# A change to a kernel

A Trainium2 kernel in Tile. Each change is traced through the code before it is run; then its result is given, and at the end why.

## The inputs

The reference program's inputs, by name, type and shape:

~~~text
x: float32 [16, 1024, 128]
adj: float32 [16, 1024, 1024]
nodemask: int32 [16, 1024]
L0_gnn_W_self_w: float32 [128, 128]
L0_gnn_W_self_b: float32 [128]
L0_gnn_W_nb_w: float32 [128, 128]
L0_gnn_W_nb_b: float32 [128]
L0_gnn_A1_w: float32 [256, 128]
L0_gnn_A1_b: float32 [128]
L0_gnn_A2_w: float32 [128, 1]
L0_gnn_A2_b: float32 [1]
L1_gnn_Wr1: float32 [128, 128]
L1_gnn_Wx1: float32 [128, 128]
L1_gnn_b1: float32 [128]
L1_gnn_g1: float32 [128]
L1_gnn_be1: float32 [128]
L1_gnn_Wr2: float32 [128, 128]
L1_gnn_Wx2: float32 [128, 128]
L1_gnn_b2: float32 [128]
L1_gnn_g2: float32 [128]
L1_gnn_be2: float32 [128]
L1_gnn_Wr3: float32 [128, 128]
L1_gnn_Wx3: float32 [128, 128]
L1_gnn_b3: float32 [128]
L1_gnn_g3: float32 [128]
L1_gnn_be3: float32 [128]
L1_gnn_Wl: float32 [384, 128]
L1_gnn_bl: float32 [128]
L2_gnn_W: float32 [128, 128]
L2_gnn_b: float32 [128]
L3_gnn_B: float32 [128, 128]
~~~

## The kernel

This version passes the check below. Parts that the changes do not touch are left out, as marked.

~~~python
from contextlib import ExitStack
import numpy as np
import concourse.bass as bass
import concourse.tile as tile
from concourse import mybir
from concourse._compat import with_exitstack
from concourse.masks import make_identity
F32 = mybir.dt.float32
F32R = mybir.dt.float32r
BF16 = mybir.dt.bfloat16
F16 = mybir.dt.float16
I32 = mybir.dt.int32
# ... lines 13 to 16 left out
PSUM = bass.MemoryType.PSUM
DRAM = bass.MemoryType.DRAM
B, N, F = 16, 1024, 128
P = 128
T = N // P
LN_EPS = 1e-5
# ... lines 23 to 30 left out
class Consts:
    pass
def load_consts(nc, cp, t):
# ... lines 34 to 38 left out
    c.mhalf = cp.tile([P, T], F32, name="mhalf")
    nc.gpsimd.memset(c.mhalf, -0.5)
    c.half = cp.tile([P, T], F32, name="half")
    nc.gpsimd.memset(c.half, 0.5)
    return c
def layernorm_tail(nc, small, c, z, mv, out):
    ve = small.tile([P, T], F32, name="ve")
    nc.gpsimd.tensor_tensor(ve, mv[:, :, 1], c.eps, ALU.add)
    rstd = small.tile([P, T], F32, name="rstd")
    nc.gpsimd.tensor_tensor(rstd, ve, c.mhalf, ALU.pow)
    for it in range(T):
        nc.vector.tensor_scalar(
            out[:, it, :], z[:, it, :], mv[:, it, 0:1], rstd[:, it : it + 1],
            op0=ALU.subtract, op1=ALU.mult,
        )
def row_stats(nc, small, z, mv, n=P):
    st = small.tile([P, 6], F32, name="st")
    nc.vector.bn_stats(st[:n], z)
    nc.vector.bn_aggr(mv, st[:n])
def load_mask(nc, cp, t):
    mask_i = cp.tile([P, B * T], I32, name="mask_i")
    nc.sync.dma_start(mask_i, t["mask_rows"])
    mf = cp.tile([P, B * T], F32, name="mf")
    nc.vector.tensor_copy(mf, mask_i)
    return mf
NG, W, C = 10, 104, 128
NP = NG * W
E = W + 1
LAST = N - (NG - 1) * W
BANDS = NG // 2
UNITS = NG + 1
CHUNKS = ((0, 4), (4, 8), (8, 11))
# ... lines 71 to 85 stand in the diff
    i = np.arange(P)
    same = i[:, None] == i[None, :]
    upper = i[:, None] < i[None, :]
    rank = np.zeros((P, E), np.float16)
    rank[:W, :W] = upper[:W, :W] + EDGE * same[:W, :W]
    rank[:W, W] = 1
    arrays["k_rank"] = rank
    offs = np.zeros((P, P), np.float16)
    offs[:W] = upper[:W]
    arrays["k_offs"] = offs
    step = (same.astype(np.float16) - (i[:, None] == i[None, :] + 1)).astype(np.float16)
    step[:, W:] = 0
    arrays["k_step"] = step
    arrays["k_slot"] = np.ascontiguousarray(np.broadcast_to(i, (P, P)).astype(np.float16))
# ... lines 100 to 105 stand in the diff
    ep = ctx.enter_context(tc.tile_pool(name="t_e", bufs=1))
    cp = ctx.enter_context(tc.tile_pool(name="t_c", bufs=1))
    lp = ctx.enter_context(tc.tile_pool(name="t_l", bufs=2))
    sm = ctx.enter_context(tc.tile_pool(name="t_s", bufs=4))
    ps_w = ctx.enter_context(tc.tile_pool(name="t_pw", bufs=2, space=PSUM))
    ps_g = ctx.enter_context(tc.tile_pool(name="t_pg", bufs=3, space=PSUM))
    ps_a = ctx.enter_context(tc.tile_pool(name="t_pa", bufs=1, space=PSUM))
    def load(name, shape, dtype=F16):
        w = (cp if name == "k_id" else ep).tile(shape, dtype, name=name)
        nc.sync.dma_start(w, t[name])
        return w
    MT = [ep.tile([P, NG, (NG - 1) * W + P], F16, name=f"mask{i}") for i in range(2)]
    for m in MT:
        nc.gpsimd.memset(m[:W, :, N:], 0.0)
        nc.gpsimd.memset(m[64:W, NG - 1, :N], 0.0)
    QS = [ep.tile([P, UNITS, C], F16, name=f"qs{i}") for i in range(2)]
    for q in QS:
        nc.gpsimd.memset(q[:W, :, W:], 0.0)
    k_rank = load("k_rank", [P, E])
    k_offs = load("k_offs", [P, P])
    k_step = load("k_step", [P, P])
    k_slot = load("k_slot", [P, C])
    k_slot_edge = load("k_slot_edge", [P, C], F32)
    k_id_col = load("k_id_col", [P, 1])
    w_all = ep.tile([P, 4 * F], F32, name="w_all")
# ... lines 131 to 137 stand in the diff
    k_id = load("k_id", [P, W])
    w_a2 = cp.tile([P, F], F32, name="w_a2")
    nc.sync.dma_start(w_a2, row_broadcast(t["L0_gnn_A2_w"], F))
    with tc.tile_pool(name="t_w", bufs=1) as wp:
        def weight(name, src, shape=[P, F]):
            w = wp.tile(shape, F32, name=name)
            nc.sync.dma_start(w, src)
            return w
        wsT = weight("wsT", t["wsT"])
        wnT = weight("wnT", t["wnT"])
        a1_i = weight("a1_i", t["L0_gnn_A1_w"][0:F, :])
        a1_j = weight("a1_j", t["L0_gnn_A1_w"][F : 2 * F, :])
        nc.sync.dma_start(w_all[:, :F], t["L0_gnn_W_nb_w"])
        nc.sync.dma_start(w_all[:, 3 * F :], t["L0_gnn_W_self_w"])
        pw = ps_w.tile([P, 512], F32, name="pw")
        nc.tensor.matmul(pw[:, :F], wsT, a1_i, start=True, stop=True)
        nc.tensor.matmul(pw[:, F : 2 * F], wnT, a1_j, start=True, stop=True)
        nc.scalar.copy(w_all[:, F : 3 * F], pw[:, : 2 * F])
# ... lines 156 to 158 left out
        nc.vector.tensor_copy(bs_all, bs.to_broadcast([P, P]))
        bn_all = wp.tile([P, P], F32, name="bn_all", tag="wnT")
        nc.vector.tensor_copy(bn_all, bn.to_broadcast([P, P]))
# ... lines 162 to 164 left out
        pw = ps_w.tile([P, 512], F32, name="pw")
        nc.tensor.matmul(pw[:, :F], bs_all, a1_i, start=True, stop=False)
        nc.tensor.matmul(pw[:, :F], bn_all, a1_j, start=False, stop=True)
        bias = wp.tile([P, 2, F], F32, name="bias")
        nc.vector.tensor_tensor(bias[:, 0, :], pw[:, :F], a1_b, ALU.add)
        nc.vector.tensor_tensor(bias[:, 1, :], row_s, row_n, ALU.add)
        rows = wp.tile([P, 2, F], F32, name="rows")
        part = wp.tile([P, 2, F], BF16, name="part")
        for k in range(3):
            nc.vector.tensor_copy(part, bias)
            nc.vector.tensor_tensor(bias, bias, part, ALU.subtract)
            if k == 0:
                nc.vector.tensor_scalar(rows, part, c.ident[:, 0:1], None, op0=ALU.mult)
            else:
                nc.vector.scalar_tensor_tensor(
                    rows, part, c.ident[:, k : k + 1], rows, op0=ALU.mult, op1=ALU.add
                )
        nc.vector.tensor_copy(bias3, rows)
    self_edge = cp.tile([P, B, NG], F32, name="self_edge")
    nc.sync.dma_start(self_edge, t["adj_diag"])
    nc.vector.tensor_scalar(self_edge, self_edge, 0.0, None, op0=ALU.is_gt)
    OWN = [ep.tile([P, NG, 2, F + 1], F32, name=f"own{i}") for i in range(2)]
    seen_one_way = cp.tile([P, B * BANDS, 2], F32, name="seen_one_way")
    seen_total = cp.tile([P, B], F32, name="seen_total")
    seen_score = cp.tile([P, B], F32, name="seen_score")
    seen_self = cp.tile([P, B * NG], F32, name="seen_self")
    seen_z = cp.tile([P, B * NG], F32, name="seen_z")
    for s in (seen_one_way, seen_total, seen_score, seen_self):
        nc.vector.memset(s, 0.0)
    nc.vector.memset(seen_z, 1.0)
    S = {}
    PA = [ps_a.tile([P, 512], F32, name=f"pa{k}") for k in range(3)]
    G3, OVER = 3 * (F + 1), 512 - 3 * (F + 1)
    def sums_of(s):
        if s < NG - 1:
# ... lines 200 to 519 stand in the diff
HALF = B // 2
def pattern_constants(arrays):
    i = np.arange(P)
    less = (i[:, None] < i[None, :]).astype(np.float16)
    same = (i[:, None] == i[None, :]).astype(np.float16)
    arrays["q_less"] = less
    arrays["q_slot"] = less - np.float16(1)
    arrays["q_same"] = same
    run = np.ones((P, N), np.float16)
    run[:, :P] = less + same * np.float16(1 + EDGE)
    arrays["q_run"] = run
    node = np.arange(1, N + 1).astype(np.float16)
    arrays["q_node"] = np.ascontiguousarray(np.broadcast_to(node.reshape(T, P).T[:, :, None], (P, T, P)))
    arrays["q_one_up"] = np.ascontiguousarray(np.broadcast_to(node[:P], (P, P)))
def rolling(tasks, most, lag):
    todo, active, ended = list(tasks), [], set()
    while todo or active:
        for task in list(todo):
            name, kind, steps, after = task
            same = [a for a in active if a[1] == kind]
            if len(same) < most[kind] and (not same or same[-1][3] >= lag) and ended.issuperset(after):
                active.append([name, kind, steps, 0])
                todo.remove(task)
        for a in list(active):
            try:
                next(a[2])
                a[3] += 1
            except StopIteration:
                active.remove(a)
                ended.add(a[0])
@with_exitstack
def phase_pattern(ctx, tc, t, c, mask_d, slots_d, x1_d, keep, flags):
# ... lines 552 to 555 left out
    wp = ctx.enter_context(tc.tile_pool(name="q_w", bufs=2))
    sm = ctx.enter_context(tc.tile_pool(name="q_s", bufs=4))
    lp = ctx.enter_context(tc.tile_pool(name="q_l", bufs=1))
    ps_s = ctx.enter_context(tc.tile_pool(name="q_ps", bufs=4, space=PSUM))
    ps_b = ctx.enter_context(tc.tile_pool(name="q_pb", bufs=2, space=PSUM))
    def load(name, shape, dtype=F16):
        w = kp.tile(shape, dtype, name=name)
        nc.sync.dma_start(w, t[name])
        return w
# ... lines 565 to 567 left out
    run = load("q_run", [P, N])
# ... lines 569 to 579 left out
    base = cp.tile([P, B, T, P], F16, name="base")
    RB = cp.tile([P, B, P], F16, name="rb")
    V = cp.tile([P, B, P], F32, name="v_all")
# ... lines 583 to 596 left out
    def slots(k, chosen, upto):
# ... lines 598 to 602 left out
        oh = wp.tile([P, T, P], F16, name="oh", bufs=3)
# ... lines 604 to 608 left out
    def nodes(k, oh, pc):
# ... lines 610 to 612 left out
        first = float(k % B * N)
# ... lines 614 to 616 left out
    def inner(k0, k1):
        k = slice(k0, k1)
        at = sm.tile([P, k1 - k0], F32, name="at")
# ... lines 620 to 629 left out
    def find(b):
# ... lines 631 to 659 left out
        for last in range(2):
# ... lines 661 to 671 left out
        oh = slots(b, cand, upto)
# ... lines 673 to 689 left out
        pg = ps_b.tile([P, T, P], F32, name="pg", tag="pb")
# ... lines 691 to 711 left out
        junk = sm.tile([P, P], BF16, name="junk_e", bufs=2)
# ... lines 713 to 719 left out
        pb = ps_b.tile([P, T, P], F32, name="pt", tag="pb")
# ... lines 721 to 736 left out
        def wide(name, dtype=F16):
# ... lines 738 to 767 left out
        nc.vector.scalar_tensor_tensor(up, rb, EDGE, rm, op0=ALU.is_ge, op1=ALU.is_gt)
        w1, w2 = tiny("w1"), tiny("w2")
        nc.vector.tensor_scalar(w1, h, EDGE, None, op0=ALU.add)
        nc.vector.scalar_tensor_tensor(w2, h, 2.0, big, op0=ALU.mult, op1=ALU.mult)
        nc.vector.tensor_scalar(w2, w2, EDGE, None, op0=ALU.add)
        py = ps_b.tile(shape, F32, name="py", tag="pb")
# ... lines 774 to 778 left out
        nc.vector.scalar_tensor_tensor(low, py, EDGE, y1, op0=ALU.is_ge, op1=ALU.mult)
# ... lines 780 to 789 left out
        own = wide("own")
# ... lines 791 to 804 left out
        pt = ps_b.tile(shape, F32, name="pt", tag="pb")
# ... lines 806 to 822 left out
        nc.scalar.activation(e1, pb, AF.Sign, bias=below[:, b : b + 1], scale=-1.0)
# ... lines 824 to 837 left out
        oh = slots(B + b, lone, upto)
# ... lines 839 to 873 left out
def phase_conv(ctx, tc, t, c, x1_d, x1T_d, slots_d, keep, uT_d):
    nc = tc.nc
    wp = ctx.enter_context(tc.tile_pool(name="b_w", bufs=2))
    cp = ctx.enter_context(tc.tile_pool(name="b_c", bufs=1))
    small = ctx.enter_context(tc.tile_pool(name="b_s", bufs=4))
    ps_q = ctx.enter_context(tc.tile_pool(name="b_pq", bufs=3, space=PSUM))
    ps_t = ctx.enter_context(tc.tile_pool(name="b_pt", bufs=2, space=PSUM))
    SETS = B + 4
    ORDER = [s for g in range(4) for s in (4 * g, 4 * g + 1, B + g, 4 * g + 2, 4 * g + 3)]
# ... lines 883 to 897 left out
        part = wp.tile([P, F], BF16, name="part", bufs=1)
# ... lines 899 to 912 left out
        shift = wp.tile([P, P], F32, name="shift", bufs=1)
        nc.vector.tensor_copy(shift, bn[:, 1:2].to_broadcast([P, P]))
        pt = ps_t.tile([P, 4, P], F32, name="pt")
# ... lines 916 to 918 left out
        pt = ps_t.tile([P, 4, P], F32, name="pt")
# ... lines 920 to 928 left out
    for layer in (1, 2, 3):
# ... lines 930 to 932 left out
        bias = wp.tile([P, F], F32, name="bias")
# ... lines 934 to 943 left out
        bias = spread(bias, "rows")
        if layer == 1:
            bias_u = bias
        H, Q, R, S, U = {}, {}, {}, {}, {}
# ... lines 948 to 963 left out
                    pt = ps_t.tile([P, 4, P], F32, name="pt")
# ... lines 965 to 969 left out
            pq = Q[i] = ps_q.tile([P, T, F], F32, name="pq")
# ... lines 971 to 980 left out
                    pt = ps_t.tile([P, 4, P], F32, name="pt")
# ... lines 982 to 1030 left out
                pt = ps_t.tile([P, 4, P], F32, name="pt")
# ... lines 1032 to 1053 left out
        mv = small.tile([P, 2], F32, name="mv")
# ... lines 1055 to 1064 left out
        sc = small.tile([P, 2], F32, name="sc")
# ... lines 1066 to 1090 left out
def phase_end(ctx, tc, t, c, x1_d, keep, uT_d, ys, out, flags):
# ... lines 1092 to 1094 left out
    wp = ctx.enter_context(tc.tile_pool(name="e_w", bufs=2))
    small = ctx.enter_context(tc.tile_pool(name="e_s", bufs=4))
    ps_p = ctx.enter_context(tc.tile_pool(name="e_pp", bufs=3, space=PSUM))
    ps_g = ctx.enter_context(tc.tile_pool(name="e_pg", bufs=3, space=PSUM))
    ps_t = ctx.enter_context(tc.tile_pool(name="e_pt", bufs=2, space=PSUM))
    S = {}
    def load(b):
        s = S[b] = Consts()
        s.x = wp.tile([P, T, F], F32, name="x", bufs=3)
        nc.sync.dma_start(s.x, x1_d[b].rearrange("(t p) f -> p t f", p=P))
        s.h = []
        for l in range(3):
            hT = wp.tile([P, N], F32, name=f"h{l}")
            nc.sync.dma_start(hT, uT_d[l][b])
            s.h.append(hT)
# ... lines 1110 to 1131 left out
            s.mv = small.tile([P, T, 2], F32, name="mv")
            s.rstd = small.tile([P, T], F32, name="rstd")
# ... lines 1134 to 1136 left out
        ve = small.tile([P, 4], F32, name="ve")
# ... lines 1138 to 1163 left out
            s.xT = wp.tile([P, N], F32, name="xT")
        pt = ps_t.tile([P, 4, P], F32, name="pt")
# ... lines 1166 to 1188 left out
        pg = ps_g.tile([P, F + 1], F32, name="pg")
# ... lines 1190 to 1197 left out
        pg = neighbours(b, it, vals[b % 2], F + 1)
# ... lines 1199 to 1217 left out
        pg = neighbours(b, it, s.v, F)
# ... lines 1219 to 1227 left out
            shift = small.tile([P, 4], F32, name="shift")
# ... lines 1229 to 1231 left out
    def store(b, half):
        s, y = S[b], ys[b % 2]
        for j in range(4):
            it = half * 4 + j
            nc.scalar.activation(
                y[:, it, :], s.x[:, it, :], AF.Identity, scale=s.rstd[:, it : it + 1],
                bias=s.shift[half][:, j : j + 1],
            )
        if half:
            nc.sync.dma_start(out[b].rearrange("(t p) f -> p t f", p=P), y)
    def negative(b, jt):
        junk = wp.tile([P, N], BF16, name="neg", bufs=1)
# ... lines 1244 to 1248 left out
    for half in range(2):
# ... lines 1250 to 1254 left out
    for half in range(2):
        turn(0, half)
    for half in range(2):
# ... lines 1258 to 1312 left out
    lp = ctx.enter_context(tc.tile_pool(name="a_l", bufs=2))
# ... lines 1314 to 1316 left out
    def load(name, src, shape):
        w = cp.tile(shape, F32, name=name)
        nc.sync.dma_start(w, src)
        return w
# ... lines 1321 to 1345 left out
        xT = lp.tile([P, N], F32, name="xT", bufs=1)
# ... lines 1347 to 1352 left out
        for w, bias, w2, bias2, to in (
            (w_self, b_self, a1_i, a1_b, d.aT), (w_nb, b_nb, a1_j, None, d.cT)
        ):
# ... lines 1356 to 1381 left out
        d.mv = lp.tile([P, T, 2], F32, name="mv_rows")
# ... lines 1383 to 1390 left out
        nc.vector.tensor_reduce(nmax, sc, AX.X, ALU.max, negate=True)
# ... lines 1392 to 1394 left out
        nc.scalar.activation(e, sc, AF.Exp, bias=nmax, accum_out=total)
# ... lines 1396 to 1399 left out
        for half in range(2):
# ... lines 1401 to 1425 left out
        xT1 = lp.tile([P, T, P], F32, name="x1T", tag="eT")
        for half in range(2):
# ... lines 1428 to 1433 left out
    for _ in prepare(0):
# ... lines 1435 to 1450 left out
            sc = ps_sc.tile([P, N], F32, name="sc")
# ... lines 1452 to 1473 left out
        for _ in g:
# ... lines 1475 to 1482 left out
    def load(name, src, shape):
        w = cp.tile(shape, F32, name=name)
        nc.sync.dma_start(w, src)
        return w
# ... lines 1487 to 1501 left out
    S = {}
    def build_rows(k, r0):
        if r0 == 0:
            S[k] = dp.tile([P, P, P], U8, name="S")
        ld = dp.tile([P, AC, P], F32, name="adj_seg")
# ... lines 1507 to 1514 left out
        ld = dp.tile([P, CH, P], U8, name="rt_seg")
# ... lines 1516 to 1539 left out
                    pt = ps_d.tile([P, 8, P], BF16, name="pt")
# ... lines 1541 to 1590 left out
    for _ in dilation():
# ... lines 1592 to 1600 left out
    ps_g = ctx.enter_context(tc.tile_pool(name="b_pg", bufs=4, space=PSUM))
# ... lines 1602 to 1614 left out
        bias = wp.tile([P, F], F32, name="bias")
# ... lines 1616 to 1619 left out
                pt = ps_t.tile([P, 4, P], F32, name="pt")
# ... lines 1621 to 1662 left out
                pg = ps_g.tile([P, F + 1], F32, name="pg")
# ... lines 1664 to 1675 left out
                junk = small.tile([P, F], F32, name="junk", bufs=2)
# ... lines 1677 to 1689 left out
        mv = small.tile([P, 2], F32, name="mv")
# ... lines 1691 to 1694 left out
        sc = small.tile([P, 2], F32, name="sc")
# ... lines 1696 to 1708 left out
    ps_g = ctx.enter_context(tc.tile_pool(name="c_pg", bufs=4, space=PSUM))
# ... lines 1710 to 1727 left out
        xT = wp.tile([P, N], F32, name="xT")
        for half in range(2):
            pt = ps_t.tile([P, 4, P], F32, name="pt")
# ... lines 1731 to 1734 left out
    S = {}
# ... lines 1736 to 1751 left out
        mv = small.tile([P, T, 2], F32, name="mv")
# ... lines 1753 to 1768 left out
        xT = turned(s.x)
# ... lines 1770 to 1775 left out
        mv = small.tile([P, T, 2], F32, name="mv")
        for it in range(T):
            pg = ps_g.tile([P, F + 1], F32, name="pg")
# ... lines 1779 to 1794 left out
        xT = turned(s.x)
# ... lines 1796 to 1800 left out
        mv = small.tile([P, T, 2], F32, name="mv")
        for it in range(T):
            pg = ps_g.tile([P, F + 1], F32, name="pg")
# ... lines 1804 to 1841 left out
    x1_d = [dram.tile([N, F], F32, name=f"x1_d{b}") for b in range(B)]
    x1T_d = dram.tile([B, F, N], F32, name="x1T_d")
    mask_d = dram.tile([B, N, N], F16, name="mask_d")
# ... lines 1845 to 1847 left out
    keep.index = cp.tile([P, 2 * B], I32, name="keep_index")
# ... lines 1849 to 1886 left out
    arrays = {k: np.ascontiguousarray(v) for k, v in inputs.items()}
# ... lines 1888 to 1918 left out
~~~

## The check

Each version is built for the chip and then run in the instruction-level simulator with its race detector on. The run must end, and the outputs must be finite and agree with the reference within bounds. A version can fail by a data race, a semaphore race, a deadlock, NaN or inf, wrong values, a read of memory that it has not written, or a refusal by the build. The simulator fills memory that was never written with NaN and refuses most reads of bytes that still belong to an earlier tile. Tile gives a tile its slot at its first write; tiles of one tag take their slots in the order in which the code first writes them, while other ready work may be reordered; a deadlock over slots is found when the kernel is built. The race detector takes semaphore waits and drains, with what follows from them, as order. Queue order serves between TensorE's matmuls and transposes, except in the row-tile case below; on another engine it does not order a compute instruction's write after an earlier compute instruction's read, whatever the distance. It also counts as data races, when nothing orders them, two engines on one PSUM bank and 32-partition quadrant, reads included; two matmuls from different row tiles of one tiling mode into one bank and quadrant; and two Pool instructions in which different Q7 cores both read or both write the same 16 partitions, the cores being counted from each operand's start partition. A wait on an engine's compute instruction covers its earlier compute instructions. Most reads of SBUF or PSUM bytes last written under another tensor's name are refused, padding included.

## Change 1, to the kernel above

~~~diff
--- before.py
+++ after.py
@@ -71,15 +71,6 @@
 EDGE = 256.0
 SCORE_MAX = 60.0
 FLAGS = 11
-def weave(*threads):
-    threads = [[g, n, 0] for g, n in threads if g is not None]
-    while threads:
-        t = min(threads, key=lambda x: x[2] / x[1])
-        try:
-            next(t[0])
-            t[2] += 1
-        except StopIteration:
-            threads.remove(t)
 def band(r):
     return [(i, j) for i in (r, NG - 1 - r) for j in range(i, NG)]
 def constants(arrays):
@@ -100,6 +91,16 @@
     arrays["k_slot_edge"] = np.ascontiguousarray(np.broadcast_to(i + EDGE, (P, P)).astype(np.float32))
     arrays["k_id"] = np.ascontiguousarray(np.broadcast_to(i[:W] + 1, (P, W)).astype(np.float16))
     arrays["k_id_col"] = (i[:, None] + 1).astype(np.float16)
+def as_traced(tc, first):
+    last = {}
+    for i in tc.nc.cur_bb.bb.instructions[first:]:
+        if i.engine in last:
+            tc.add_manual_dep(
+                i, last[i.engine].name,
+                mybir.DependencyInfo(mybir.DependencyClass.NoSync, mybir.DependencyReason.DATA),
+                reason="as_traced",
+            )
+        last[i.engine] = i
 @with_exitstack
 def phase_att(ctx, tc, t, c, x1_d, x1T_d, mask_d, flags):
     nc = tc.nc
@@ -131,7 +132,7 @@
     bias3 = ep.tile([P, 2, F], BF16, name="bias3")
     off_diag = ep.tile([P, W], F16, name="off_diag")
     nc.vector.tensor_scalar(off_diag, c.ident[:, :W], 0.0, None, op0=ALU.is_equal)
-    zeros = ep.tile([P, 512], BF16, name="zeros")
+    zeros = ep.tile([P, P], BF16, name="zeros")
     nc.vector.memset(zeros, 0.0)
     ones = ep.tile([P, W], BF16, name="ones_w")
     nc.vector.memset(ones, 1.0)
@@ -200,320 +201,432 @@
             return ((s // 3, s % 3 * (F + 1), slice(0, F + 1)),)
         return (0, G3, slice(0, OVER)), (1, G3, slice(OVER, F + 1))
     def clear(k):
-        nc.tensor.matmul(PA[k][:W], zeros[:, :W], zeros, start=True, stop=True, skip_group_check=True)
-    def masks(b):
-        mt = MT[b % 2]
-        engine, queue = (nc.gpsimd, nc.sync) if b else (nc.vector, nc.scalar)
-        for s in range(NG):
-            n = W if s < NG - 1 else LAST
-            ld = lp.tile([P, N], F32, name="ld")
-            queue.dma_start(ld[:n], t["adjT"][b, s * W : s * W + n, :])
-            engine.tensor_scalar(mt[:n, s, :N], ld[:n], 0.0, None, op0=ALU.is_gt)
-            d = mt[:n, s, s * W : (s + 1) * W]
-            engine.tensor_tensor(d, d, off_diag[:n], ALU.mult)
-            nc.sync.dma_start(mask_d[b, s * W : s * W + n, :], mt[:n, s, :N])
-            yield
-    def projections(b):
+        nc.tensor.matmul(
+            PA[k][:W].rearrange("p (a f) -> p a f", f=P), zeros[:, :W],
+            zeros.unsqueeze(1).to_broadcast([P, 4, P]), start=True, stop=True, skip_group_check=True,
+        )
+    def load_mask_rows(b, s):
+        n = W if s < NG - 1 else LAST
+        ld = lp.tile([P, N], F32, name="ld")
+        (nc.sync if b else nc.scalar).dma_start(ld[:n], t["adjT"][b, s * W : s * W + n, :])
+        return ld
+    def mask_rows(b, s, ld):
+        mt, n = MT[b % 2], W if s < NG - 1 else LAST
+        engine = nc.gpsimd if b else nc.vector
+        engine.tensor_scalar(mt[:n, s, :N], ld[:n], 0.0, None, op0=ALU.is_gt)
+        d = mt[:n, s, s * W : (s + 1) * W]
+        engine.tensor_tensor(d, d, off_diag[:n], ALU.mult)
+        return lambda: nc.sync.dma_start(mask_d[b, s * W : s * W + n, :], mt[:n, s, :N])
+    def begin(b):
         d = S[b] = Consts()
-        xT = lp.tile([P, NP], F32, name="xT", bufs=1)
-        nc.sync.dma_start(xT, t["xTp"][b])
+        d.xT = lp.tile([P, NP], F32, name="xT", bufs=1)
+        nc.sync.dma_start(d.xT, t["xTp"][b])
         d.parts = {}
         d.own = OWN[b % 2]
         nc.gpsimd.memset(d.own[:W, :, 0, F : F + 1], 1.0)
         d.sc = lp.tile([P, BANDS * UNITS * 2], F32, name="sc")
-        nc.vector.memset(d.sc, 0.0)
+        nc.gpsimd.memset(d.sc, 0.0)
         d.off = lp.tile([P, BANDS * UNITS], F32, name="off")
-        nc.vector.memset(d.off, 0.0)
-        for s in (*range(4, NG), *range(4)):
-            pw = ps_w.tile([P, 512], F32, name="pw")
+        nc.gpsimd.memset(d.off, 0.0)
+    def projection(b, s):
+        d = S[b]
+        def products():
+            pw = d.pw = ps_w.tile([P, 512], F32, name="pw")
             nc.tensor.matmul(
-                pw[:W], xT[:, s * W : (s + 1) * W], w_all, start=True, stop=False, skip_group_check=True
+                pw[:W], d.xT[:, s * W : (s + 1) * W], w_all, start=True, stop=False, skip_group_check=True
             )
             nc.tensor.matmul(
                 pw[:W].rearrange("p (a f) -> p a f", f=F)[:, 1::2, :], ones, bias3, start=False, stop=True,
                 skip_group_check=True,
             )
+        def readers():
+            pw = d.pw
             hi = d.parts[s] = lp.tile([P, 2, 3 * F], F32R, name=f"parts{s}", bufs=1 if s < 4 else 2)
             z = sm.tile([P, F], F32, name="z_self", bufs=2)
             nc.scalar.copy(hi[:W, 0, :], pw[:W, : 3 * F])
+            nc.scalar.copy(z[:W], pw[:W, 2 * F : 3 * F])
             nc.scalar.copy(d.own[:W, s, :, :F], pw[:W].rearrange("p (a f) -> p a f", f=F)[:, ::3, :])
-            nc.scalar.copy(z[:W], pw[:W, 2 * F : 3 * F])
-            yield
             nc.vector.tensor_tensor(hi[:W, 1, :], pw[:W, : 3 * F], hi[:W, 0, :], ALU.subtract)
             nc.vector.tensor_tensor(z[:W], pw[:W, F : 2 * F], z[:W], ALU.add)
             k = b * NG + s
             nc.vector.scalar_tensor_tensor(
                 z[:W], z[:W], 0.0, w_a2[:W], op0=ALU.max, op1=ALU.mult, accum_out=seen_self[:W, k : k + 1]
             )
-            yield
+        return products, readers
+    def self_weight(b):
+        d = S[b]
         d.es = sm.tile([P, NG], F32, name="es", bufs=2)
-        k = slice(b * NG, (b + 1) * NG)
-        nc.scalar.activation(d.es[:W], seen_self[:W, k], AF.Exp)
-        yield
+        nc.scalar.activation(d.es[:W], seen_self[:W, b * NG : (b + 1) * NG], AF.Exp)
         nc.gpsimd.tensor_tensor(d.es[:W], d.es[:W], self_edge[:W, b, :], ALU.mult)
-        yield
-    OH = {}
-    def blocks(b, r):
-        d = S[b]
-        mt = MT[b % 2]
-        todo = band(r)
-        k = b * BANDS + r
-        pw = ps_w.tile([P, 512], F32, name="pw")
-        for n, (i, j) in enumerate(todo):
+    V = {}
+    def pieces():
+        return [(n0, min(4, UNITS - n0)) for n0 in range(0, UNITS, 4)]
+    def block(x):
+        if x not in V and x < B * BANDS:
+            v = V[x] = Consts()
+            v.x = x
+            b, v.r = divmod(x, BANDS)
+            v.d, v.mt, v.q, v.todo = S[b], MT[b % 2], QS[x % 2], band(v.r)
+        return V.get(x)
+    def counts(v, pw):
+        for n, (i, j) in enumerate(v.todo):
             nc.tensor.matmul(
-                pw[:, n : n + 1], mt[:W, j, i * W : i * W + P], k_rank[:W, W : W + 1], start=True, stop=True
+                pw[:, n : n + 1], v.mt[:W, j, i * W : i * W + P], k_rank[:W, W : W + 1], start=True, stop=True
             )
-        cnt = sm.tile([P, UNITS], F16, name="cnt", bufs=2)
-        nc.scalar.copy(cnt[:W], pw[:W, :UNITS])
-        yield
-        nc.tensor.matmul(pw[:, 16 : 16 + UNITS], k_offs[:W], cnt[:W], start=True, stop=True)
-        off = d.off[:E, r * UNITS : (r + 1) * UNITS]
-        nc.scalar.copy(off, pw[:E, 16 : 16 + UNITS])
-        yield
-        g = sm.tile([P, UNITS, C], F16, name="g", bufs=1)
+    def copy_counts(v, pw):
+        v.cnt = sm.tile([P, UNITS], F16, name="cnt", bufs=3)
+        nc.scalar.copy(v.cnt[:W], pw[:W, :UNITS])
+    def offsets(v, pw):
+        nc.tensor.matmul(pw[:, :UNITS], k_offs[:W], v.cnt[:W], start=True, stop=True)
+    def copy_offsets(v, pw):
+        v.off = v.d.off[:E, v.r * UNITS : (v.r + 1) * UNITS]
+        nc.scalar.copy(v.off, pw[:E, :UNITS])
+    def beyond(v, n0, m):
+        if n0 == 0:
+            v.g = sm.tile([P, UNITS, C], F16, name="g", bufs=1)
+        nc.gpsimd.tensor_tensor(
+            v.g[:E, n0 : n0 + m, :], k_slot[:E].unsqueeze(1).to_broadcast([E, m, C]),
+            v.off[:, n0 : n0 + m].unsqueeze(2).to_broadcast([E, m, C]), ALU.is_ge,
+        )
+    def ranks(v, n0, m, pw):
+        pq = pw[:, : 4 * W].rearrange("p (n w) -> p n w", w=W)
+        nc.tensor.matmul(
+            pq[:, :m, :], k_offs[:W], v.cnt[:W, n0 : n0 + m].unsqueeze(2).to_broadcast([W, m, W]),
+            start=True, stop=False,
+        )
+        for n in range(m):
+            i, j = v.todo[n0 + n]
+            nc.tensor.matmul(
+                pq[:, n, :], v.mt[:W, j, i * W : i * W + P], k_rank[:W, :W], start=False, stop=n == m - 1
+            )
+    def copy_ranks(v, n0, m, pw):
+        pq = pw[:, : 4 * W].rearrange("p (n w) -> p n w", w=W)
+        nc.scalar.copy(v.q[:W, n0 : n0 + m, :W], pq[:W, :m, :])
+    def one_way(v, half):
+        i = (v.r, NG - 1 - v.r)[half]
+        at, nb = half * (NG - v.r), NG - i
+        junk = sm.tile([P, NG, W], BF16, name="one_way", bufs=1)
+        nc.vector.scalar_tensor_tensor(
+            junk[:W, :nb, :], v.q[:W, at : at + nb, :W], EDGE,
+            v.mt[:W, i, i * W : NP].rearrange("p (n w) -> p n w", w=W),
+            op0=ALU.is_ge, op1=ALU.not_equal, accum_out=seen_one_way[:W, v.x, half : half + 1],
+        )
+    def steps(v, n0, m, pw):
+        nc.tensor.matmul(
+            pw[:, : m * C].rearrange("p (n c) -> p n c", c=C), k_step[:E], v.g[:E, n0 : n0 + m, :],
+            start=True, stop=True,
+        )
+    def copy_steps(v, n0, m, pw):
+        if n0 == 0:
+            v.o = sm.tile([P, UNITS, 2, C], BF16, name="oh_b", bufs=1)
+        nc.scalar.copy(
+            v.o[:W, n0 : n0 + m, 0, :], pw[:W, : m * C].rearrange("p (n c) -> p n c", c=C)
+        )
+    def others(v, n0, m, pw):
+        for n in range(m):
+            nc.tensor.matmul(
+                pw[:, n * C : (n + 1) * C], v.q[:W, n0 + n, :], v.o[:W, n0 + n, 0, :], start=True, stop=True
+            )
+    def copy_others(v, n0, m, pw):
+        if n0 == 0:
+            v.ends = lp.tile([P, UNITS, 2, C], F32R, name="oh")
         nc.vector.tensor_tensor(
-            g[:E],
-            k_slot[:E].unsqueeze(1).to_broadcast([E, UNITS, C]),
-            off.unsqueeze(2).to_broadcast([E, UNITS, C]),
-            ALU.is_ge,
-        )
-        yield
-        q = QS[k % 2]
-        for n0 in range(0, UNITS, 4):
-            m = min(4, UNITS - n0)
-            pw = ps_w.tile([P, 512], F32, name="pw")
-            pq = pw[:, : 4 * W].rearrange("p (n w) -> p n w", w=W)
-            nc.tensor.matmul(
-                pq[:, :m, :], k_offs[:W], cnt[:W, n0 : n0 + m].unsqueeze(2).to_broadcast([W, m, W]),
-                start=True, stop=False,
-            )
-            for n in range(m):
-                i, j = todo[n0 + n]
-                nc.tensor.matmul(
-                    pq[:, n, :], mt[:W, j, i * W : i * W + P], k_rank[:W, :W], start=False, stop=n == m - 1
-                )
-            nc.scalar.copy(q[:W, n0 : n0 + m, :W], pq[:W, :m, :])
-            yield
-        at = 0
-        for half, i in enumerate((r, NG - 1 - r)):
-            nb = NG - i
-            junk = sm.tile([P, NG, W], BF16, name="one_way", bufs=1)
-            nc.vector.scalar_tensor_tensor(
-                junk[:W, :nb, :], q[:W, at : at + nb, :W], EDGE,
-                mt[:W, i, i * W : NP].rearrange("p (n w) -> p n w", w=W),
-                op0=ALU.is_ge, op1=ALU.not_equal, accum_out=seen_one_way[:W, k, half : half + 1],
-            )
-            at += nb
-            yield
-        o = sm.tile([P, UNITS, 2, C], BF16, name="oh_b", bufs=1)
-        wide = OH[b, r] = Consts()
-        wide.ends = lp.tile([P, UNITS, 2, C], F32R, name="oh")
-        for n0 in range(0, UNITS, 4):
-            m = min(4, UNITS - n0)
-            pw = ps_w.tile([P, 4, C], F32, name="pw")
-            nc.tensor.matmul(pw[:, :m, :], k_step[:E], g[:E, n0 : n0 + m, :], start=True, stop=True)
-            nc.scalar.copy(o[:W, n0 : n0 + m, 0, :], pw[:W, :m, :])
-            yield
-        for n0 in range(0, UNITS, 4):
-            m = min(4, UNITS - n0)
-            pw = ps_w.tile([P, 4, C], F32, name="pw")
-            for n in range(m):
-                nc.tensor.matmul(pw[:, n, :], q[:W, n0 + n, :], o[:W, n0 + n, 0, :], start=True, stop=True)
-            nc.vector.tensor_tensor(
-                o[:W, n0 : n0 + m, 1, :], pw[:W, :m, :],
-                k_slot_edge[:W].unsqueeze(1).to_broadcast([W, m, C]), ALU.is_equal,
-            )
-            nc.scalar.copy(wide.ends[:W, n0 : n0 + m], o[:W, n0 : n0 + m])
-            yield
-        pw = ps_w.tile([P, 512], F32, name="pw")
+            v.o[:W, n0 : n0 + m, 1, :], pw[:W, : m * C].rearrange("p (n c) -> p n c", c=C),
+            k_slot_edge[:W].unsqueeze(1).to_broadcast([W, m, C]), ALU.is_equal,
+        )
+        nc.scalar.copy(v.ends[:W, n0 : n0 + m], v.o[:W, n0 : n0 + m])
+    def numbers(v, pw):
         for n in range(UNITS):
             for e in range(2):
                 nc.tensor.matmul(
-                    pw[:, 2 * n + e : 2 * n + e + 1], o[:W, n, e, :], k_id_col[:W], start=True, stop=True
-                )
-            if n % 4 == 3:
-                yield
-        wide.ids = sm.tile([P, 2 * UNITS], F16, name="ids", bufs=3)
-        nc.scalar.copy(wide.ids, pw[:, : 2 * UNITS])
-        yield
+                    pw[:, 2 * n + e : 2 * n + e + 1], v.o[:W, n, e, :], k_id_col[:W], start=True, stop=True
+                )
+    def copy_numbers(v, pw):
+        v.ids = sm.tile([P, 2 * UNITS], F16, name="ids", bufs=3)
+        nc.scalar.copy(v.ids, pw[:, : 2 * UNITS])
+    def bank_job(*parts):
+        bank = []
+        def products():
+            bank.append(ps_w.tile([P, 512], F32, name="pw"))
+            for f, g, args, at in parts:
+                f(*args, bank[0][:, at:])
+        def readers():
+            for f, g, args, at in parts:
+                g(*args, bank[0][:, at:])
+        return products, readers
+    def block_job(x, s):
+        if s < 6:
+            v = block(x + 1)
+            f, g = ((steps, copy_steps), (others, copy_others))[s // 3]
+            return [bank_job((f, g, (v, *pieces()[s % 3]), 0))] if v else []
+        v, w, z = block(x + 2), block(x + 3), block(x + 1)
+        parts = []
+        if v:
+            parts.append((ranks, copy_ranks, (v, *pieces()[s - 8]), 0))
+        if s == 8 and w:
+            parts.append((counts, copy_counts, (w,), 4 * W))
+        if s == 10 and w:
+            parts.append((offsets, copy_offsets, (w,), 4 * W))
+        if s == 10 and z:
+            parts.append((numbers, copy_numbers, (z,), 4 * W + 16))
+        return [bank_job(*parts)] if parts else []
     def reversed_parts(x, step=1):
         return bass.AP(
             tensor=x.tensor, offset=x.offset + 2 * F, ap=[list(x.ap[0]), [-F * step, 4 - step], [1, F]]
         )
-    G = {}
-    def gather(b, r, lo, hi):
-        d = S[b]
-        wide = OH[b, r]
-        todo = band(r)
+    G, WE = {}, {}
+    def numbered(b, r, lo, hi):
         n = 2 * (hi - lo)
-        we = lp.tile([P, 8, W], F32, name="we")
+        we = WE[b, r, lo] = lp.tile([P, 8, W], F32, name="we")
         nc.vector.tensor_tensor(
             we[:, :n, :], k_id.unsqueeze(1).to_broadcast([P, n, W]),
-            wide.ids[:, 2 * lo : 2 * hi].unsqueeze(2).to_broadcast([P, n, W]), ALU.is_equal,
-        )
-        hg = lp.tile([P, 4, 2, F + 1], F32, name="hg", bufs=3)
-        G[b, r, lo] = we, hg
-        for u in range(lo, hi):
-            i, j = todo[u]
-            own, other = wide.ends[:W, u, 0, :], wide.ends[:W, u, 1, :]
-            pg = ps_g.tile([P, 4, F], F32, name="pg")
-            flat = pg.rearrange("p a f -> p (a f)")
-            ways = 2 if j > i else 1
-            first, step = (0, 1) if ways == 2 else (F, 2)
-            for p in range(2):
+            V[b * BANDS + r].ids[:, 2 * lo : 2 * hi].unsqueeze(2).to_broadcast([P, n, W]), ALU.is_equal,
+        )
+    def gather(b, r, u):
+        d, wide = S[b], V[b * BANDS + r]
+        i, j = band(r)[u]
+        own, other = wide.ends[:W, u, 0, :], wide.ends[:W, u, 1, :]
+        pg = ps_g.tile([P, 4, F], F32, name="pg")
+        flat = pg.rearrange("p a f -> p (a f)")
+        ways = 2 if j > i else 1
+        first, step = (0, 1) if ways == 2 else (F, 2)
+        for p in range(2):
+            nc.tensor.matmul(
+                flat[:, first : 3 * F], own, d.parts[i][:W, p, first:], start=p == 0, stop=False,
+                skip_group_check=True,
+            )
+        for p in range(2):
+            nc.tensor.matmul(
+                pg[:, 1::step, :], other, reversed_parts(d.parts[j][:W, p, :], step), start=False,
+                stop=p == 1, skip_group_check=True,
+            )
+        return pg, ways
+    def weigh(b, r, u, pg, ways):
+        d = S[b]
+        hg = G[b, r, u] = lp.tile([P, 2, F + 1], F32, name="hg", bufs=9)
+        at = (r * UNITS + u) * 2
+        for e in range(ways):
+            junk = sm.tile([P, F], BF16, name="junk", bufs=2)
+            nc.vector.scalar_tensor_tensor(
+                junk, pg[:, 1 + e, :], 0.0, w_a2, op0=ALU.max, op1=ALU.mult,
+                accum_out=d.sc[:, at + e : at + e + 1],
+            )
+        nc.scalar.activation(hg[:, :ways, F], d.sc[:, at : at + ways], AF.Exp)
+        for e in range(ways):
+            nc.scalar.activation(hg[:, e, :F], pg[:, 3 - 3 * e, :], AF.Copy, scale=hg[:, e, F : F + 1])
+    def scatter(b, r, u):
+        hg, lo = G.pop((b, r, u)), min(u // 4, len(CHUNKS) - 1) * 4
+        we = WE[b, r, lo]
+        i, j = band(r)[u]
+        for e, s in enumerate((i, j)[: 2 if j > i else 1]):
+            for bank, at, part in sums_of(s):
                 nc.tensor.matmul(
-                    flat[:, first : 3 * F], own, d.parts[i][:W, p, first:], start=p == 0, stop=False,
-                    skip_group_check=True,
-                )
-            for p in range(2):
-                nc.tensor.matmul(
-                    pg[:, 1::step, :], other, reversed_parts(d.parts[j][:W, p, :], step), start=False,
-                    stop=p == 1, skip_group_check=True,
-                )
-            at = (r * UNITS + u) * 2
-            for e in range(ways):
-                junk = sm.tile([P, F], F32, name="junk", bufs=2)
-                nc.vector.scalar_tensor_tensor(
-                    junk, pg[:, 1 + e, :], 0.0, w_a2, op0=ALU.max, op1=ALU.mult,
-                    accum_out=d.sc[:, at + e : at + e + 1],
-                )
-            nc.scalar.activation(hg[:, u - lo, :ways, F], d.sc[:, at : at + ways], AF.Exp)
-            for e in range(ways):
-                nc.scalar.activation(
-                    hg[:, u - lo, e, :F], pg[:, 3 - 3 * e, :], AF.Copy, scale=hg[:, u - lo, e, F : F + 1]
-                )
-            yield
-    def scatter(b, r, lo, hi):
-        we, hg = G.pop((b, r, lo))
-        todo = band(r)
-        for u in range(lo, hi):
-            i, j = todo[u]
-            for e, s in enumerate((i, j)[: 2 if j > i else 1]):
-                for bank, at, part in sums_of(s):
-                    nc.tensor.matmul(
-                        PA[bank][:W, at : at + part.stop - part.start], we[:, 2 * (u - lo) + e, :],
-                        hg[:, u - lo, e, part], start=False, stop=True, skip_group_check=True,
+                    PA[bank][:W, at : at + part.stop - part.start], we[:, 2 * (u - lo) + e, :],
+                    hg[:, e, part], start=False, stop=True, skip_group_check=True,
+                )
+    def collect(b, k):
+        d = S[b]
+        for s in (*range(3 * k, 3 * k + 3), NG - 1):
+            for bank, at, part in sums_of(s):
+                if bank == k:
+                    nc.vector.scalar_tensor_tensor(
+                        d.own[:W, s, 0, part], d.own[:W, s, 0, part], d.es[:W, s : s + 1],
+                        PA[k][:W, at : at + part.stop - part.start], op0=ALU.mult, op1=ALU.add,
                     )
-            yield
-        if hi == UNITS:
-            OH.pop((b, r))
-    def collect(b):
+        if b + 1 < B:
+            clear(k)
+    def end_load(b):
         d = S[b]
         d.x = lp.tile([P, NG, F], F32, name="x_rows", bufs=1)
         nc.sync.dma_start(d.x[:W], t["xp"][b].rearrange("(s p) f -> p s f", p=W))
-        for k in range(3):
-            for s in (*range(3 * k, 3 * k + 3), NG - 1):
-                for bank, at, part in sums_of(s):
-                    if bank == k:
-                        nc.vector.scalar_tensor_tensor(
-                            d.own[:W, s, 0, part], d.own[:W, s, 0, part], d.es[:W, s : s + 1],
-                            PA[k][:W, at : at + part.stop - part.start], op0=ALU.mult, op1=ALU.add,
-                        )
-            if b + 1 < B:
-                clear(k)
-            yield
-    def finish(b):
-        d = S.pop(b)
-        x, h = d.x, d.own[:, :, 0, :]
-        k = slice(b * NG, (b + 1) * NG)
-        nc.vector.tensor_copy(seen_z[:W, k], h[:W, :, F])
-        rz = sm.tile([P, NG], F32, name="rz", bufs=2)
-        nc.vector.tensor_scalar(rz[:W], h[:W, :, F], 1e-20, None, op0=ALU.max)
-        nc.vector.reciprocal(rz[:W], rz[:W])
-        yield
-        mv = sm.tile([P, NG, 2], F32, name="mv", bufs=2)
-        rstd = sm.tile([P, NG], F32, name="rstd", bufs=2)
-        shift = sm.tile([P, NG], F32, name="shift", bufs=2)
-        for s in (*range(4, NG), *range(4)):
-            nc.vector.scalar_tensor_tensor(
-                h[:W, s, :F], h[:W, s, :F], rz[:W, s : s + 1], d.own[:W, s, 1, :F], op0=ALU.mult, op1=ALU.add
-            )
-            if s % 2:
-                yield
-            nc.vector.scalar_tensor_tensor(
-                x[:W, s, :], h[:W, s, :F], 0.0, x[:W, s, :], op0=ALU.max, op1=ALU.add
-            )
-            row_stats(nc, sm, x[:W, s, :], mv[:W, s, :], W)
-            yield
+    def end_seen(b):
+        d = S[b]
         nc.vector.tensor_reduce(seen_total[:, b : b + 1], d.off, AX.X, ALU.max)
         nc.vector.tensor_reduce(seen_score[:, b : b + 1], d.sc, AX.X, ALU.max)
+    def end_divide(b):
+        d = S[b]
+        h, k = d.own[:, :, 0, :], slice(b * NG, (b + 1) * NG)
+        d.rz = sm.tile([P, NG], F32, name="rz", bufs=2)
+        d.mv = sm.tile([P, NG, 2], F32, name="mv", bufs=2)
+        d.rstd = sm.tile([P, NG], F32, name="rstd", bufs=2)
+        d.shift = sm.tile([P, NG], F32, name="shift", bufs=2)
+        nc.vector.tensor_copy(seen_z[:W, k], h[:W, :, F])
+        nc.vector.tensor_scalar(d.rz[:W], h[:W, :, F], 1e-20, None, op0=ALU.max)
+        nc.vector.reciprocal(d.rz[:W], d.rz[:W])
+    def end_group(b, s):
+        d = S[b]
+        x, h = d.x[:W, s, :], d.own[:W, s, 0, :F]
+        nc.vector.scalar_tensor_tensor(
+            h, h, d.rz[:W, s : s + 1], d.own[:W, s, 1, :F], op0=ALU.mult, op1=ALU.add
+        )
+        nc.vector.scalar_tensor_tensor(x, h, 0.0, x, op0=ALU.max, op1=ALU.add)
+        row_stats(nc, sm, x, d.mv[:W, s, :], W)
+    def end_root(b, lo=0, hi=NG):
+        d, s = S[b], slice(lo, hi)
         ve = sm.tile([P, NG], F32, name="ve", bufs=2)
-        nc.gpsimd.tensor_scalar(ve[:W], mv[:W, :, 1], LN_EPS, None, op0=ALU.add)
-        nc.gpsimd.tensor_tensor(rstd[:W], ve[:W], c.mhalf[:W, 0:1].to_broadcast([W, NG]), ALU.pow)
-        nc.gpsimd.tensor_tensor(shift[:W], mv[:W, :, 0], rstd[:W], ALU.mult)
-        nc.gpsimd.tensor_scalar(shift[:W], shift[:W], -1.0, None, op0=ALU.mult)
-        for _ in range(8 if b + 1 < B else 0):
-            yield
-        for s in range(NG):
-            nc.scalar.activation(
-                x[:W, s, :], x[:W, s, :], AF.Identity, scale=rstd[:W, s : s + 1], bias=shift[:W, s : s + 1]
-            )
-            yield
-        m = (NG - 1) * W
-        nc.gpsimd.dma_start(x1_d[b][:m].rearrange("(s p) f -> p s f", p=W), x[:W, : NG - 1, :])
-        nc.gpsimd.dma_start(x1_d[b][m:], x[:LAST, NG - 1, :])
-        for s0 in range(0, NG, 4):
-            m = min(4, NG - s0)
-            pw = ps_w.tile([P, 512], F32, name="pw")
+        nc.gpsimd.tensor_scalar(ve[:W, s], d.mv[:W, s, 1], LN_EPS, None, op0=ALU.add)
+        nc.gpsimd.tensor_tensor(
+            d.rstd[:W, s], ve[:W, s], c.mhalf[:W, 0:1].to_broadcast([W, hi - lo]), ALU.pow
+        )
+        nc.gpsimd.tensor_tensor(d.shift[:W, s], d.mv[:W, s, 0], d.rstd[:W, s], ALU.mult)
+        nc.gpsimd.tensor_scalar(d.shift[:W, s], d.shift[:W, s], -1.0, None, op0=ALU.mult)
+    def end_norm(b, s):
+        d = S[b]
+        x = d.x[:W, s, :]
+        nc.scalar.activation(x, x, AF.Identity, scale=d.rstd[:W, s : s + 1], bias=d.shift[:W, s : s + 1])
+    def end_store(b):
+        x, m = S[b].x, (NG - 1) * W
+        nc.sync.dma_start(x1_d[b][:m].rearrange("(s p) f -> p s f", p=W), x[:W, : NG - 1, :])
+        nc.sync.dma_start(x1_d[b][m:], x[:LAST, NG - 1, :])
+    def end_turn(b, s0):
+        x, m = S[b].x, min(4, NG - s0)
+        d = S[b]
+        def products():
+            pw = d.pt = ps_w.tile([P, 512], F32, name="pw")
             for s in range(m):
                 nc.tensor.transpose(pw[:, s * W : (s + 1) * W], x[:W, s0 + s, :], c.ident[:W, :W])
-            x1T = lp.tile([P, 4 * W], F32, name="x1T")
-            nc.scalar.copy(x1T[:, : m * W], pw[:, : m * W])
+        def readers():
+            x1T = d.x1T = lp.tile([P, 4 * W], F32, name="x1T")
+            nc.scalar.copy(x1T[:, : m * W], d.pt[:, : m * W])
+        def store():
             n = min(N - s0 * W, m * W)
-            nc.gpsimd.dma_start(x1T_d[b][:, s0 * W : s0 * W + n], x1T[:, :n])
-            yield
-            yield
+            nc.sync.dma_start(x1T_d[b][:, s0 * W : s0 * W + n], d.x1T[:, :n])
+        return products, readers, store
     for k in range(3):
         clear(k)
-    weave((masks(0), 1), (projections(0), 2))
-    weave((blocks(0, 0), 1))
-    todo = [(b, r, *ch) for b in range(B) for r in range(BANDS) for ch in CHUNKS]
-    PER = BANDS * len(CHUNKS)
-    fin = nxt = None
-    for k, (b, r, lo, hi) in enumerate(todo):
-        at = k % PER
-        if at == 0 and b + 1 < B:
-            side, parts = masks(b + 1), projections(b + 1)
-        if lo == 0 and k + 3 < len(todo):
-            nxt = blocks(*todo[k + 3][:2])
-        threads = [(gather(b, r, lo, hi), hi - lo)]
-        if k:
-            add, n = scatter(*todo[k - 1]), todo[k - 1][3] - todo[k - 1][2]
-            if b and at == 1:
-                add, n = after(collect(b - 1), add), n + 3
-            threads.append((add, n))
+    begin(0)
+    for s in range(NG):
+        mask_rows(0, s, load_mask_rows(0, s))()
+        for f in projection(0, s):
+            f()
+    self_weight(0)
+    def run(*parts):
+        for f in bank_job(*parts):
+            f()
+    for x in range(3):
+        v = block(x)
+        run((counts, copy_counts, (v,), 0))
+        run((offsets, copy_offsets, (v,), 0))
+        if x == 2:
+            break
+        for n0, m in pieces():
+            beyond(v, n0, m)
+        for n0, m in pieces():
+            run((ranks, copy_ranks, (v, n0, m), 0))
+        if x == 1:
+            continue
+        for f, g in ((steps, copy_steps), (others, copy_others)):
+            for n0, m in pieces():
+                run((f, g, (v, n0, m), 0))
+        run((numbers, copy_numbers, (v,), 0))
+        for half in range(2):
+            one_way(v, half)
+    first = len(nc.cur_bb.bb.instructions)
+    ORDER = (*range(4, NG), *range(4))
+    SLOTS = BANDS * UNITS
+    END_GROUP = (6, 7, 10, 11, 16, 17, 21, 22, 27, 28)
+    owed, read, later = [], [], {}
+    ld = {}
+    def do(at, f, *args):
+        later.setdefault(at, []).append((f, args))
+    def mask_step(b, s):
+        store = mask_rows(b, s, ld.pop((b, s)))
+        do(at + 3, store)
+    for b in range(1, B):
+        base = (b - 2) * SLOTS + 40
+        for s in range(NG):
+            when = base + 4 * s if b > 1 else 3 * s
+            do(max(when - 3, 0), lambda b, s: ld.update({(b, s): load_mask_rows(b, s)}), b, s)
+            do(when, mask_step, b, s)
+    for at in range(B * SLOTS):
+        b, n = divmod(at, SLOTS)
+        r, u = divmod(n, UNITS)
+        x = at // UNITS
+        for f in read:
+            f()
+        for f, args in later.pop(at, []):
+            f(*args)
+        jobs, read = [], []
+        if u in (6, 7):
+            if b + 1 < B:
+                jobs.append(projection(b + 1, ORDER[2 * r + u - 6]))
+        else:
+            jobs += block_job(x, u)
+        v = block(x + 1)
+        if v and u in (2, 4):
+            one_way(v, u == 4)
+        v = block(x + 2)
+        if v and u in (4, 6, 8):
+            beyond(v, *pieces()[u // 2 - 2])
         if b + 1 < B:
-            if at < 12:
-                threads.append((take(side, 1), 1))
-            if at >= 3:
-                threads.append((take(parts, 2), 2))
-        if nxt is not None:
-            threads.append((take(nxt, 7 if lo < 8 else 99), 7))
-        if fin is not None:
-            threads.append((take(fin, 4), 4))
-        weave(*threads)
-        if b and at == 1:
-            fin = finish(b - 1)
-    weave((scatter(*todo[-1]), 1))
-    for g in (fin, collect(B - 1), finish(B - 1)):
-        for _ in g:
-            pass
+            if n == 5:
+                begin(b + 1)
+            if n == 53:
+                do(at + 1, self_weight, b + 1)
+        if b:
+            if n == 0:
+                end_load(b - 1)
+            if 3 <= n < 6:
+                collect(b - 1, n - 3)
+            if n == 4:
+                end_seen(b - 1)
+            if n == 6:
+                end_divide(b - 1)
+            if n in END_GROUP:
+                end_group(b - 1, ORDER[END_GROUP.index(n)])
+            if n == 30:
+                end_root(b - 1)
+            if 33 <= n < 33 + NG:
+                end_norm(b - 1, n - 33)
+            if n == 45:
+                end_store(b - 1)
+            if n in (46, 48, 50):
+                *job, store = end_turn(b - 1, 2 * (n - 46))
+                jobs.append(job)
+                do(at + 4, store)
+        pg = gather(b, r, u)
+        for f, g in jobs:
+            f()
+            read.append(g)
+        if u in (1, 3, 9):
+            lo = {1: 0, 3: 4, 9: 8}[u]
+            numbered(b, r, lo, dict(CHUNKS)[lo])
+        weigh(b, r, u, *pg)
+        owed.append((b, r, u))
+        if not (b and n in (3, 4, 5)):
+            for _ in range(2 if len(owed) > 4 else 1):
+                if len(owed) > 3:
+                    scatter(*owed.pop(0))
+    as_traced(tc, first)
+    for f in read:
+        f()
+    b = B - 1
+    for k in sorted(later):
+        for f, args in later[k]:
+            f(*args)
+    for x in owed:
+        scatter(*x)
+    end_load(b)
+    for k in range(3):
+        collect(b, k)
+    end_seen(b)
+    end_divide(b)
+    for lo in (0, 5):
+        for s in range(lo, lo + 5):
+            end_group(b, s)
+        end_root(b, lo, lo + 5)
+        for s in range(lo, lo + 5):
+            end_norm(b, s)
+    end_store(b)
+    for s0 in range(0, NG, 4):
+        for f in end_turn(b, s0):
+            f()
     for k, (s, limit, op) in enumerate((
         (seen_one_way.rearrange("p a b -> p (a b)"), 0.0, ALU.is_gt), (seen_total, float(C), ALU.is_gt),
         (seen_score, SCORE_MAX, ALU.is_gt), (seen_self, SCORE_MAX, ALU.is_gt), (seen_z, 1e-20, ALU.is_lt),
     )):
         nc.vector.tensor_scalar(s, s, limit, None, op0=op)
         nc.vector.tensor_reduce(flags[:, k : k + 1], s, AX.X, ALU.max)
-def after(*gens):
-    for g in gens:
-        yield from g
-def take(g, n):
-    for _ in range(n):
-        try:
-            next(g)
-        except StopIteration:
-            return
-        yield
 KEEP = 10
 ROUNDS = 5
 GROUPS = ((0, 6), (6, 12), (12, 16))
~~~

### Trace

1. The diff, hunk by hunk.
   - `weave` goes; `as_traced` comes, which chains every instruction after `first` to its predecessor on the same engine.
   - `zeros` shrinks to `[P, P]`, and `clear` reads it broadcast to 4×128 over a `PA` bank.
   - The generators become step functions in one loop of 16×55 steps. Touched, among others: tags `pw`, `ld`, `xT`, `sc`, `off`, `parts*`, `cnt`, `g`, `oh_b`, `oh`, `ids`, `we`, `hg` (9 buffers, one unit each), `x_rows`, `x1T`; buffers `MT`, `QS`, `OWN`, `PA`.
   - `finish` splits into `end_*`, `after` and `take` go, and stores move to `nc.sync`.

2. `clear`: `PA[k][:W]` viewed as [104, 4, 128] matches the moving operand `zeros.unsqueeze(1).to_broadcast([P, 4, P])`. That is 512 fp32 columns, one bank, the per-matmul limit the Trainium skill gives under PSUM. The memset writes all 128 columns of `zeros`. Closed.

3. Does the fixed engine order deadlock on slots? The chains follow trace order on each engine, so it is enough that each new tile is traced after the last access of the tile it replaces.
   - `pw` (2 buffers): readers run at the start of the next step (`for f in read: f()`), before new products. Steps n=46, 48, 50 have two jobs, hence two live tiles. Fits.
   - `hg` (9): steady `owed` is 3 after a pop. Steps n=3, 4, 5 do not pop, giving 4, 5, 6; n=6 reaches 7 and pops two. Maximum 7.
   - `we` (2): `numbered` at u=1, 3, 9. At u=9 the chunk at 0 must be done: unit 3 is scattered by step 6, or 7 in the delayed case. At the next u=3 the chunk at 8 has its unit 10 scattered at u=2.
   - `g` (1): `beyond` for block x+2 starts at u=4; `steps` of x+1 read the old one at u=0..2. `oh_b` (1): first written by readers at u=1, old one last read by `numbers` at the preceding u=10. `oh` (2): first written at u=4, when block x-1 is finished.
   - `parts0..3` (1): replaced at n=40, 41, 51, 52; last gathers of groups 0..3 fall in r=0..3, ending by n=43 for group 3.
   - `sc` and `off` (2): new ones at n=5, after `end_seen(b - 1)` at n=4. `x_rows` (1): new at n=0, old last read at n=50 of the preceding batch.
   No slot cycle appears.

4. PSUM shared by parts of one job: ranks use columns 0..415, counts or offsets 416..426, numbers 432..453. Each `start=True` clears the bank's bits, but the rank group is complete before the next part begins, and data stays. Columns are disjoint. Closed.

5. Masks: for batch b>1 rows are written from n=40 of batch b-2 to n=21 of batch b-1. The earlier user of that `MT` is last read by `one_way` at n=37 of batch b-2, and the new batch is first read by a matmul in `counts` at n=30. For b=1, rows go at steps 0 to 27. Loads precede their use: `later[0]` holds load 0, mask 0, load 1 in that order. Closed.

6. Sums: at n=0, 1, 2 the three owed units of batch b-1 are scattered, then `collect(b - 1, n - 3)` runs at n=3, 4, 5 and clears each bank. New scatters begin at n=6. The `PA` handover holds.

7. `OWN`: does `begin(b + 1)` meet batch b-1, whose parity is the same? `begin` runs `nc.gpsimd.memset(d.own[:W, :, 0, F : F + 1], 1.0)` at n=5, placed before `collect` in that step. Take b=1: `begin(2)` sets column F of `OWN[0]` to 1. `collect(0, 0)` at n=3 and `collect(0, 1)` at n=4 have already put the totals of groups 0..5 there, and of group 9 (its second part is columns 125..128 from bank 1). Then `end_divide(0)` at n=6 reads `h[:W, :, F]` and finds 1.0 for those groups. Groups 6..8 are collected after the memset and come out right. Tile orders these accesses as traced, so there is no race: the normaliser of seven groups is simply lost, for batches 0 to 13. The removed code read the totals at chunk 2 and started projections at chunk 3. This is a certain wrong value, met only when outputs are compared.

8. Transposed output: `store` reads `d.x1T` when it is called, not when it is created. Jobs for s0 = 0, 4, 8 are issued at n=46, 48, 50; their readers, at n=47, 49, 51, set `d.x1T` to tiles A, B, C. The stores are queued by `do(at + 4, store)`, so they run at n=50, 52, 54.
   - n=50: the store for s0=0 runs with `d.x1T` = B. It writes B's 416 columns to the place of groups 0..3.
   - n=51: `x1T = d.x1T = lp.tile(...)` makes C, and `nc.scalar.copy(x1T[:, : m * W], ...)` with m = min(4, 10-8) = 2 writes 208 columns.
   - n=52: the store for s0=4 runs with C. Its n is min(1024 - 416, 416) = 416, so it reads `C[:, :416]`.
   - n=54: the store for s0=8 reads C's first 192 columns, which are written.

9. Who wrote C's columns 208..415? No instruction under C's name does. The tag has two slots, and A and B were each filled for 416 columns, so C sits in a slot whose bytes 832..1663 per partition last belonged to A or B. That read is of another tile's bytes, which the simulator refuses. Could another order save it? The tile object is bound while tracing, so no schedule changes which tile the DMA reads. It happens first in b=1, at step 55+52=107, for batch 0. The tail calls products, readers and store in turn and is right there.

10. Remaining places. `end_norm` ends at n=42, before `end_store` at n=45. `self_weight(b + 1)` at n=54 follows the last projection readers at n=52. `ids` are copied at u=0 and used at u=1. No Pool operand is in PSUM: `beyond` reads `k_slot` and `off` in SBUF, and `own`, `sc`, `off` memsets are SBUF. SBUF growth is small: `hg` goes from 3×4 units to 9, and `zeros` shrinks.

11. Weighing: two certain faults. The lost normalisers (step 7) give finite wrong numbers, found only at the end. The late store (steps 8, 9) reads 208 columns that C never wrote, and stops the run during batch 1's steps, whatever the schedule. Nothing points to a refusal or a slot cycle at build. The forecast is a refused read of another tile's data.

Verdict before the run: it reads memory that it has not written, or goes out of bounds (chance of passing: 3 in 100).

### Result

The version was refused by the build.

~~~text
AssertionError: tensor_tensor on nc.gpsimd: is_ge with in0 dt.float16, in1 dt.float32 and out dt.float16 has no Pool-engine datapath: with a floating-point out the Pool engine runs only pow, or add, subtract and mult on floating-point inputs (neuron-cc: NCC_IBIR766 "the Pool engine only supports pow/add/subtract/mult for float TensorTensor", or NCC_IXCG966 / NCC_IXCG083 when in0 is a 32- or 64-bit integer); use nc.vector.tensor_tensor
  line 2029, in kernel: kernel_body(tc, t, out)
  line 1970, in kernel_body: phase_att(tc, t, c, x1_d, x1T_d, mask_d, flags)
  line 513, in phase_att: beyond(v, n0, m)
  line 287, in beyond: nc.gpsimd.tensor_tensor(
~~~

## Trying a fix

The message refuses a `tensor_tensor` on `nc.gpsimd`: op `is_ge`, in0 float16, in1 float32, out float16. These are `k_slot`, `v.off` and `v.g` in `beyond`, reached first from the loop over the opening blocks. With a floating-point output this Pool instruction has only pow, add, subtract and mult. The removed `blocks` compared the same operands on `nc.vector`; the change moved them to Pool. Step 10 checked only that they lie in SBUF. A repair can supply an engine with the comparison, and Vector keeps the split in pieces. The other printed Pool `tensor_tensor` calls use add, mult or pow. Two faults behind it are mended too: for step 7, the ones column moves into `self_weight`, after `end_divide`; for steps 8 and 9, each `end_turn` keeps its own holder.

~~~diff
--- before.py
+++ after.py
@@ -224,5 +224,4 @@
         d.parts = {}
         d.own = OWN[b % 2]
-        nc.gpsimd.memset(d.own[:W, :, 0, F : F + 1], 1.0)
         d.sc = lp.tile([P, BANDS * UNITS * 2], F32, name="sc")
         nc.gpsimd.memset(d.sc, 0.0)
@@ -256,4 +255,5 @@
     def self_weight(b):
         d = S[b]
+        nc.gpsimd.memset(d.own[:W, :, 0, F : F + 1], 1.0)
         d.es = sm.tile([P, NG], F32, name="es", bufs=2)
         nc.scalar.activation(d.es[:W], seen_self[:W, b * NG : (b + 1) * NG], AF.Exp)
@@ -285,5 +285,5 @@
         if n0 == 0:
             v.g = sm.tile([P, UNITS, C], F16, name="g", bufs=1)
-        nc.gpsimd.tensor_tensor(
+        nc.vector.tensor_tensor(
             v.g[:E, n0 : n0 + m, :], k_slot[:E].unsqueeze(1).to_broadcast([E, m, C]),
             v.off[:, n0 : n0 + m].unsqueeze(2).to_broadcast([E, m, C]), ALU.is_ge,
@@ -481,5 +481,5 @@
     def end_turn(b, s0):
         x, m = S[b].x, min(4, NG - s0)
-        d = S[b]
+        d = Consts()
         def products():
             pw = d.pt = ps_w.tile([P, 512], F32, name="pw")
~~~

Vector took this comparison before the change, so the refusal goes. The ones are written at n=54, after `end_divide` at n=6 and before the next `collect`. Each store now reads its own `x1T`: the first store at n=50 precedes the third tile's write at n=51, so two buffers suffice. No tile is added. The risk left is a further fault in the long fixed order, a slot cycle or a race, that the early refusal hid. Chance of passing: 66 in 100.

The patched version passed the check.

The run confirms that the build accepts the comparison on Vector and that the three repairs pass together; no run tested either trace fault's hunk alone, so neither is proven separately, and the patched version was not run on a chip. The patch cures the fault. It gives up one part of the change, the compare's move to Pool. For batches 2 to 15 the ones memset could also stand directly after `end_divide(b - 1)` at n=6, the last read of that column. No `end_divide` comes before batches 0 and 1, so theirs would need another place.

## Why change 1 failed

The rule that decides the case comes from the build's message: whether Pool can run a `tensor_tensor` depends on its ALU operation together with its operand dtypes, and a comparison into a floating-point tile is outside the list. Before the change the engine protected these lines. The mask rows' `is_gt` on Pool is a `tensor_scalar`, a form the message does not concern and the kernel already used.

On a chip. The build refuses this version, so no program exists and nothing reaches a chip.

The trace in hindsight. Step 10 stopped short. Its sentence "No Pool operand is in PSUM: `beyond` reads `k_slot` and `off` in SBUF" is true, but it tests only the memory and leaves the operation unchecked. The diff shows the move to `nc.gpsimd` with `ALU.is_ge` kept, and the dtypes are printed. Step 11's "Nothing points to a refusal" is false and rests on that gap. So does its forecast that the late store would stop the run: the build ended before any run began.

Step 10 also lists `hg` under growth; twelve units (3 buffers of 4) became 9, which is less.

The trace named two further faults, and the refusal came before either could show in a run. Step 7's early memset in `begin` holds on a recount: groups 0 to 5 and 9 lose their totals for batches 0 to 13. In the patched version `self_weight` writes the ones at n=54, long after `end_divide` at n=6. Steps 8 and 9, the late-bound `d.x1T`, also hold on the printed order: C has 208 written columns and the store reads 416.

To carry over. When a change puts a `tensor_tensor` on Pool, or alters the operation or dtypes of one that is there, check its ALU operation against its operand dtypes as well as where the operands lie: the message allows a floating-point out only pow, or add, subtract and mult on floating-point inputs.
